# A change to a kernel

A Trainium2 kernel in raw Bass. Each change is traced through the code before it is run; then its result is given, and at the end why.

## The inputs

The reference program's inputs, by name, type and shape:

~~~text
x: float32 [3125, 128]
src: int32 [100000]
dst: int32 [100000]
L0_gnn_Wl0: float32 [128, 256]
L0_gnn_bl0: float32 [256]
L0_gnn_Wr0: float32 [128, 256]
L0_gnn_Wl1: float32 [256, 128]
L0_gnn_bl1: float32 [128]
L0_gnn_Wr1: float32 [256, 128]
L0_gnn_scale0: float32 []
L0_gnn_scale1: float32 []
L1_gnn_in_W: float32 [128, 128]
L1_gnn_in_b: float32 [128]
L1_gnn_dn_W: float32 [3, 128, 128]
L1_gnn_dn_b: float32 [3, 128]
L1_gnn_dn_g: float32 [3, 128]
L1_gnn_dn_beta: float32 [3, 128]
L1_gnn_pool_w: float32 [3, 128]
L1_gnn_bot_W: float32 [128, 128]
L1_gnn_bot_b: float32 [128]
L1_gnn_up_W: float32 [3, 256, 128]
L1_gnn_up_b: float32 [3, 128]
L1_gnn_up_g: float32 [3, 128]
L1_gnn_up_beta: float32 [3, 128]
L1_gnn_out_W: float32 [128, 128]
L1_gnn_out_b: float32 [128]
~~~

## The kernel

This version passes the check below. Parts that the changes do not touch are left out, as marked.

~~~python
from contextlib import ExitStack
import concourse.bass as bass
from concourse import mybir
ALU = mybir.AluOpType
ACT = mybir.ActivationFunctionType
AX = mybir.AxisListType
F32 = mybir.dt.float32
F16 = mybir.dt.float16
BF16 = mybir.dt.bfloat16
FP8 = mybir.dt.float8e4
I32 = mybir.dt.int32
U32 = mybir.dt.uint32
P = 128
NODES, FEAT, EDGES = 3125, 128, 100000
TILES = -(-NODES // P)
TAIL = NODES - (TILES - 1) * P
PAD = TILES * P
BLOCKS = 7
BLOCK = 448
COLS = BLOCKS * BLOCK
assert NODES <= COLS <= PAD
WIN = 8
WINDOWS = COLS // WIN
# ... lines 24 to 27 left out
GROUPS = 4
KEYS = TILES * WIN
CHUNK_DESTS = ((0, 6), (0, WIN), (5, WIN))
HOT_DESTS = ((0, 6), (2, WIN), (5, WIN))
LATE_WINDOWS = (NODES - 1) // WIN
BATCH = 8
# ... lines 34 to 40 stand in the diff
MOST = 15 * COUNT
BLOCK_BATCHES = BLOCK // (BATCH * WIN)
FIRST_SUMS = 4
# ... lines 44 to 50 stand in the diff
GEN_STEPS = EC + TILES
LASTS = EC // GRAIN
PACK = 4096
SUMS = [("agg", 0), ("agg", 1), ("agg", 2), ("deg", 0), ("agg", 3), ("agg", 4), ("deg", 1), ("agg", 5), ("deg", 2),
        ("agg", 6), ("deg", 3)] + [("agg", u) for u in range(7, 12)]
# ... lines 56 to 61 left out
FIRST_UNIT = 3
V_IN_B, V_DN_B, V_DN_G, V_DN_BETA, V_POOL, V_BOT_B, V_UP_B, V_UP_G, V_UP_BETA, V_OUT_B = 0, 1, 4, 7, 10, 13, 14, 17, 20, 23
# ... lines 64 to 67 left out
LEVEL_TILES = tuple(-(-n // P) for n in LAYOUT_NODES)
PITCH = (PAD,) + tuple(n + P for n in LAYOUT_NODES[1:])
SKIP_BLOCKS = (tuple((b * BLOCK, BLOCK) for b in range(BLOCKS)), ((0, 391), (391, 391), (782, 390), (1172, 390))) + (((0, 391), (391, 390)),) * 2
# ... lines 71 to 76 left out
TURN_BANKS = 3
NODE_MIDDLE = 1562.0
ROW = (PAD, 13 * P, 7 * P, 4 * P)
# ... lines 80 to 82 left out
def fours(tiles):
    return [(t, min(4, tiles - t)) for t in range(0, tiles, 4)]
def threes(tiles):
    return [(t, min(3, tiles - t)) for t in range(0, tiles, 3)]
# ... lines 87 to 110 left out
UNIT_SCALE = 8192.0
RSQRT_MAGIC = 1597463007.0
RSQRT_SCALE = 3.0 / 8.0
GROUPS4 = [(t, min(4, TILES - t)) for t in range(0, TILES, 4)]
# ... lines 115 to 127 left out
def gnn_kernel(nc, a, out):
    with ExitStack() as ctx:
# ... lines 130 to 148 left out
        parts, region3 = region34[:, 0:6400], region34[:, 6400:12800]
        ident = sb("ident", [P, P], F32)
# ... lines 151 to 156 left out
        nodebuf = sb("nodebuf", [P, PAD], F32)
# ... lines 158 to 179 left out
        tiny = sb("tiny", [P, 12, TILES], F32)
# ... lines 181 to 208 left out
        def tiles(ap):
            return ap.rearrange("p (t f) -> p t f", t=TILES)
# ... lines 211 to 215 left out
        h0t, agg0t = region2[:, 0:PAD], region2[:, PAD:2 * PAD]
        parts0 = parts[:, 0:3200].bitcast(F16).rearrange("p (t k f) -> p t k f", t=TILES, k=2)
# ... lines 218 to 295 left out
        psum = ctx.enter_context(nc.psum_tensor("psum", [P, 8, 512], F32))
# ... lines 297 to 304 left out
        gathered = [sem(f"gathered{g}") for g in range(GROUPS)]
# ... lines 306 to 310 left out
        pair_done = sem("pair_done")
        bank_free = sem("bank_free")
# ... lines 313 to 327 left out
        h0_ready = sem("h0_ready")
        h0_squared = sem("h0_squared")
        scaled0 = sem("scaled0")
        hi0_ready = sem("hi0_ready")
        parts0_ready = sem("parts0_ready")
        h0_turned = sem("h0_turned")
        h0t_ready = sem("h0t_ready")
# ... lines 335 to 421 left out
        gen_ids_ready = sem("gen_ids_ready")
        gen_hot_ready = sem("gen_hot_ready")
        skip_out = gen_used = sem("skip_out_or_gen_used")
        gen_summed = sem("gen_summed")
# ... lines 426 to 431 stand in the diff
        BOUND_TURN, FIT_TURN = 4, 12
        AGG_PASSES = ((0, 4), (4, 6), (6, BLOCKS))
        LN_PARTS = ((0, 14), (14, 20), (20, TILES))
        PROJECT_BANKS = (0, 1, 2, 3, 0, 1, 2, 3, 4, 5, 0, 1, 2)
# ... lines 436 to 459 left out
        X_ENDS = [tuple(sum(COL_BLOCKS[0][b1 - 1]) for _, b1 in PASSES[0]) if c[0] == "in" else () if c[0] == "out"
# ... lines 461 to 467 left out
        SKIP_PASSES = ((0, 0, 3, 0), (0, 3, 4, 7), (0, 4, BLOCKS, 0), (1, 0, 3, 0), (1, 3, 4, 3))
# ... lines 469 to 489 left out
        def src_block(level, m):
            at, words = gathered_src[level]
            return region12[:, at + m * words:at + (m + 1) * words]
        def dst_block(level, n):
            at, words = gathered_dst[level]
            return region12[:, at + n * words:at + (n + 1) * words]
        def up_block(level, t):
            at, words = up_block_at[level][t], ROW[level] // 4
            return region12[:, at:at + words]
        def skip_sizes(p):
            level, b0, b1, bank = SKIP_PASSES[p]
# ... lines 501 to 504 left out
        def turn_unit(level, u):
            e, halves = u % 2, half_units(level)
            k = (before(ACT_TURNS, level) if e == 0 else before(DVE_TURNS, level)) + u // 2
            bank = TURN_BANKS * e + k % TURN_BANKS
            if u < len(halves):
                g, d0, count, at, n = halves[u]
# ... lines 511 to 528 left out
        def load_x(eng, signal):
# ... lines 530 to 532 left out
            eng.dma_start(nodebuf[0:TAIL, whole:PAD], a["x"][whole:NODES, :]).then_inc(signal, DMA)
        @block.sync
        def _(sp):
# ... lines 536 to 554 left out
            sp.wait_ge(h0t_ready, len(GROUPS4))
# ... lines 556 to 558 left out
            def store_tiles(t0, t1):
                sp.dma_start(out[t0 * P:t1 * P, :].rearrange("(t p) f -> p t f", p=P),
                             nodebuf[:, t0 * P:t1 * P].rearrange("p (t f) -> p t f", f=FEAT)).then_inc(stored, DMA)
            def store_tail():
                sp.dma_start(out[whole:NODES, :], nodebuf[0:TAIL, whole:PAD]).then_inc(stored, DMA)
            with sp.If(general < 1):
# ... lines 565 to 573 left out
                sp.dma_start(xs_dram[0], nodebuf[:]).then_inc(xs_out, DMA)
# ... lines 575 to 600 left out
                sp.dma_start(nodebuf[:], xs_dram[0]).then_inc(xs_in, DMA)
# ... lines 602 to 607 left out
                sp.wait_ge(final_ready, len(GROUPS4))
                store_tail()
                sp.wait_ge(stored, (len(full_groups) + 1) * DMA)
            with sp.Else():
                load_x(sp, x_again)
                loaded = 0
                for i, (kind, level, slot, slots, norm) in enumerate(CONVS):
# ... lines 615 to 618 left out
                    if kind == "up":
                        sp.wait_ge(xs_out, DMA * 3)
                        sp.wait_ge(hw_ready, len(GROUPS4) * i)
# ... lines 622 to 634 left out
                sp.wait_ge(final_ready, len(GROUPS4))
# ... lines 636 to 639 left out
        def _(pool):
# ... lines 641 to 643 left out
            pool.memset(ident[:], 0.0).then_inc(pool_step, 1)
# ... lines 645 to 670 left out
            pool.tensor_copy(ident_h[:], ident[:]).then_inc(more_consts, 1)
# ... lines 672 to 718 left out
            with pool.Else():
# ... lines 720 to 730 left out
                for n, (what, which) in enumerate(SUMS):
# ... lines 732 to 753 left out
                    def self_loops(t):
                        pool.tensor_scalar(gen_hot, gen_cols, gen_nodes[:, t:t + 1], COUNT, ALU.is_equal, ALU.mult).then_inc(gen_hot_ready, 1)
# ... lines 756 to 772 left out
        def _(dve):
            steps = [0]
            def step(ins):
                ins.then_inc(dve_step, 1)
                steps[0] += 1
                dve.wait_ge(dve_step, steps[0])
# ... lines 779 to 792 left out
            def inverse_norms(inv, norm, squares_sum):
                half = tiny[:, 11, :]
                step(nc.vector.tensor_scalar(norm, squares_sum, 1e-30, None, ALU.max))
                rsqrt(inv, norm, half)
                step(nc.vector.tensor_scalar(inv, inv, 1e12, None, ALU.min))
                step(nc.vector.tensor_tensor(norm, squares_sum, inv, ALU.mult))
            def layernorm(src, to, junk, n):
# ... lines 800 to 802 left out
                nc.vector.tensor_tensor(tiles(src), tiles(src), per_node(total), ALU.add).then_inc(centered, 1)
                dve.wait_ge(centered, n)
                dve.wait_ge(squared, n - 1)
                step(nc.vector.tensor_reduce(total, tiles(junk), AX.X, ALU.add))
                step(nc.vector.tensor_scalar(total, total, 1.0 / FEAT, 1e-5, ALU.mult, ALU.add))
                rsqrt(inv, total, tiny[:, 11, :])
                return nc.vector.scalar_tensor_tensor(tiles(to), tiles(src), 0.0, per_node(inv), ALU.max, ALU.mult)
# ... lines 810 to 818 left out
            def fit_weights(i):
                _, _, slot, slots, _ = CONVS[i]
                fitted[0] += 1
                nc.vector.tensor_scalar(diag_fit, ident[:], fit[:, i:i + 1], None, ALU.mult).then_inc(diag_ready, 1)
# ... lines 823 to 827 left out
            nc.vector.memset(nodebuf[:, PAD - P:PAD], 0.0).then_inc(pads_zeroed, 1)
# ... lines 829 to 837 left out
            nc.vector.tensor_scalar(row_i[:].rearrange("p (g o) -> p g o", o=1), psum[:, 4:4 + GROUPS, 32:33], float(ROWS - 1), None, ALU.min).then_inc(rows_known, 1)
            dve.wait_ge(x_in, 2 * DMA)
            for t in range(TILES):
                last = nc.vector.bn_stats(stats[:, t, :], tiles(nodebuf[:])[:, t, :])
            step(last)
            shift, inv, ss, norm0, unit, apart, spread = (tiny[:, k, :] for k in (0, 1, 2, 3, 4, 5, 6))
# ... lines 844 to 851 left out
            def edge_keys(g):
                dve.wait_ge(gathered[g], DMA)
                low, high, dest = work[2 * (g % 2)].bitcast(I32), work[2 * (g % 2) + 1].bitcast(I32), edge_rows[:, g, :]
                loc = key_rows[:, g, :]
                nc.vector.tensor_scalar(low, edge_rows[:, g, :], P - 1, None, ALU.bitwise_and)
                nc.vector.tensor_scalar(high, edge_rows[:, g, :], 7, PACK // P - 1, ALU.logical_shift_right, ALU.bitwise_and)
                step(nc.vector.tensor_scalar(dest, edge_rows[:, g, :], 12, None, ALU.logical_shift_right))
# ... lines 859 to 871 stand in the diff
            dve.wait_ge(by_edge_ready, 2 * GROUPS)
            for r in range(2):
                nc.vector.memset(hot_key[:, r, 1, :, 0:HOT_DESTS[1][0] * TILES, :], 0.0)
            for b in range(BATCHES):
# ... lines 876 to 881 stand in the diff
                lo_of = by_edge[:, 0, b].rearrange("p c (j i) -> p (c j) i", i=2)
                nc.vector.tensor_tensor(hot_lo[:, r].rearrange("p c j n i -> p (c j) n i"),
                                        iota_lo[:].rearrange("p (o n) i -> p o n i", o=1).broadcast_to((P, CHUNKS * BATCH_PAIRS, P, 2)),
                                        lo_of.rearrange("p q (o i) -> p q o i", o=1).broadcast_to((P, CHUNKS * BATCH_PAIRS, P, 2)),
                                        ALU.is_equal).then_inc(hot_ready, 1)
                for c in range(CHUNKS):
                    k0, k1 = hot_keys(late)[c]
                    key_of = by_edge[:, 1, b, c].rearrange("p (j o i) -> p j o i", o=1, i=2)
                    nc.vector.tensor_tensor(hot_key[:, r, c, :, k0:k1, :],
                                            iota_key[:, k0:k1, :].rearrange("p (o n) i -> p o n i", o=1).broadcast_to((P, BATCH_PAIRS, k1 - k0, 2)),
                                            key_of.broadcast_to((P, BATCH_PAIRS, k1 - k0, 2)),
                                            ALU.is_equal).then_inc(hot_ready, 1)
            def count_uncovered():
                late, outside = missed[:, 0, :], missed[:, 1, :]
                last_batch, last_at = divmod(LATE_WINDOWS, BATCH)
# ... lines 897 to 915 left out
            def degrees(level, by_edges):
# ... lines 917 to 920 left out
                step(nc.vector.tensor_scalar(deg, psum[:, 7, 0:TILES], 1.0 / COUNT, 1.0, ALU.mult, ALU.max))
# ... lines 922 to 929 left out
            def blocks_of(unit, b0, b1, take):
                for b in range(b0, b1):
                    if b in (0, 4):
                        dve.wait_ge(agg_half, 2 * unit + (1 if b == 0 else 2))
                    take(b).then_inc(blocks_out, 1)
            def first_agg(to):
                return lambda b: nc.vector.tensor_scalar(to[:, b * BLOCK:(b + 1) * BLOCK], psum[:, b, 0:BLOCK],
                                                         1.0 / (UNIT_SCALE * COUNT), None, ALU.mult)
# ... lines 938 to 983 left out
            for n, i in enumerate(fixed):
                nc.vector.tensor_scalar(diag_fits[:, n, :], ident[:], fit[:, i:i + 1], None, ALU.mult).then_inc(diag_ready, 1)
            step(nc.vector.tensor_reduce(search[:, 16:17], uncovered[:], AX.X, ALU.add))
            dve.wait_ge(excess_ready, CHECKS)
            nc.vector.tensor_reduce(search[:, 17:18], excess[:], AX.X, ALU.add).then_inc(flag_sums_in, 1)
# ... lines 989 to 1123 left out
            def first_layer():
# ... lines 1125 to 1130 left out
                dve.sem_inc(blocks_out, BLOCKS)
                dve.wait_ge(w2_ready, 8 * DMA)
                factor, other, total = (tiny[:, k, :] for k in (1, 6, 7))
                unit, length, scaled = (tiny[:, k, :] for k in (4, 5, 2))
# ... lines 1135 to 1139 left out
                def unit_factors(n):
# ... lines 1141 to 1149 left out
                    v.tensor_scalar(scaled[:, t0:t1], scaled[:, t0:t1], 1e12, UNIT_SCALE, ALU.min, ALU.mult).then_inc(rns_ready, 1)
# ... lines 1151 to 1180 left out
            def layers(by_edges):
# ... lines 1182 to 1188 left out
                if by_edges:
# ... lines 1190 to 1200 left out
                    nc.vector.tensor_scalar(tiny[:, 4, :], tiny[:, 4, :], UNIT_SCALE, None, ALU.mult).then_inc(rns_ready, 1)
# ... lines 1202 to 1238 left out
                dve.wait_ge(h2t_ready, len(GROUPS4))
# ... lines 1240 to 1303 left out
                for i, (kind, level, slot, slots, norm) in enumerate(CONVS):
                    unit, v = FIRST_UNIT + i, nc.vector
# ... lines 1306 to 1308 left out
                    if i in UNSCALED:
                        step(v.tensor_reduce(bounds[:, slot:slot + 1], nodes_t, AX.X, ALU.max, apply_absolute_value=True))
                        v.tensor_scalar(abs_w.bitcast(I32), weights[:].bitcast(I32), 0x7FFFFFFF, None, ALU.bitwise_and).then_inc(abs_ready, 1)
                        dve.wait_ge(bound_ready, 2 + UNSCALED.index(i))
                        fit_powers(i, i + 1, psum[:, 7, 16 + i:17 + i])
                        fit_weights(i)
                    for t in range(TILES if i in POOLED else 0):
                        dve.wait_ge(hi_ready, TILES * i + t + 1)
                        v.scalar_tensor_tensor(parts0[:, t, 1, :], agg_t[:, t * P:(t + 1) * P], dcol[:, level, 0, t:t + 1],
                                               parts0[:, t, 0, :], ALU.mult, ALU.subtract).then_inc(lo_ready, 1)
# ... lines 1319 to 1334 left out
                    dve.wait_ge(blocks_out, BLOCKS * (unit + 1))
                    real = agg_t[:, 0:NODES] if level == 0 else agg_t[:, 0:COLS]
                    kept = k_all
                    if norm is None:
                        bias = vec({"in": V_IN_B, "bot": V_BOT_B, "out": V_OUT_B}[kind])
# ... lines 1340 to 1347 left out
                    else:
                        g, beta, bias = ((V_DN_G, V_DN_BETA, V_DN_B) if kind == "dn" else (V_UP_G, V_UP_BETA, V_UP_B))
# ... lines 1350 to 1381 left out
            def unet(add_x, scale_rows):
# ... lines 1383 to 1394 left out
                def turn(level):
                    for u in range(1, turns(level), 2):
                        e, k, bank, to, source = turn_unit(level, u)
# ... lines 1398 to 1403 left out
                        v.tensor_copy(to, source, saturate=False).then_inc(dve_turned, 1)
                def pick(level):
# ... lines 1406 to 1409 left out
                    at = search_at[level]
# ... lines 1411 to 1451 left out
                    def look(source, start, n):
# ... lines 1453 to 1456 left out
                        v.tensor_reduce(search[:, 16:16 + FAN], compare, AX.X, ALU.add).then_inc(totals_in, 1)
# ... lines 1458 to 1587 left out
                for i, (kind, level, slot, slots, norm) in enumerate(CONVS):
# ... lines 1589 to 1596 left out
                    if i == 5:
                        step(v.tensor_reduce(bounds[:, slot:slot + 1], level_x[3][:, 0:LAYOUT_NODES[3]], AX.X, ALU.max, apply_absolute_value=True))
                        v.tensor_scalar(abs_up.bitcast(I32), weights[:, slot:slot + 2, :].bitcast(I32), 0x7FFFFFFF, None, ALU.bitwise_and).then_inc(abs_ready, 1)
                        dve.wait_ge(bound_ready, 2 + UNSCALED.index(i))
# ... lines 1601 to 1604 left out
                    for t in range(n_src):
                        bank = 4 + t // 4 % 4
# ... lines 1607 to 1674 left out
                    if norm is not None:
                        normed += 1
                        g, beta, bias = ((V_DN_G, V_DN_BETA, V_DN_B) if kind == "dn" else (V_UP_G, V_UP_BETA, V_UP_B))
# ... lines 1678 to 1680 left out
                        v.tensor_scalar(total, mean, vec(bias + norm), None, ALU.add)
                        step(v.tensor_scalar(inv, variance, 1e-5, None, ALU.add))
                        v.tensor_scalar(minus_mean, total, -1.0, vec(bias + norm), ALU.mult, ALU.add)
# ... lines 1684 to 1695 left out
        def _(act):
# ... lines 1697 to 1699 left out
            act.dma_start(vec_rows[V_IN_B:V_IN_B + 1, :], row_of(a["L1_gnn_in_b"])).then_inc(weights_in, DMA)
            for row, name in ((V_DN_B, "dn_b"), (V_DN_G, "dn_g"), (V_DN_BETA, "dn_beta"), (V_POOL, "pool_w"),
                              (V_UP_B, "up_b"), (V_UP_G, "up_g"), (V_UP_BETA, "up_beta")):
                act.dma_start(vec_rows[row:row + 3, :], a["L1_gnn_" + name]).then_inc(weights_in, DMA)
# ... lines 1704 to 1719 stand in the diff
                    n = P // BATCH
                    nc.scalar.activation(by_edge[:, k, g * n:(g + 1) * n],
# ... lines 1722 to 1736 stand in the diff
                act.wait_ge(bank_free, BUILD_BANKS + c1 // (2 * WIN))
                if n == 0:
                    act.wait_ge(parts0_ready, 1)
                else:
                    act.wait_ge(excess_ready, n)
                nc.scalar.activation(excess_junk[:, :, 0:c1 - c0], adj_dests[:, :, c0:c1], ACT.Relu,
                                     bias=below_full[:], accum_out=excess[:, n:n + 1], saturate=False).then_inc(excess_ready, 1)
            def first_sums(b):
                act.wait_ge(sums0_done, b + 1)
                nc.scalar.activation(agg0t[:, b * BLOCK:(b + 1) * BLOCK], psum[:, 6 + b % 2, 0:BLOCK], ACT.Copy,
                                     scale=1.0 / (UNIT_SCALE * COUNT)).then_inc(sums0_out, 1)
            def sum_squares(b):
# ... lines 1749 to 1768 stand in the diff
            sum_squares(BLOCKS - 2)
            def general_first_layer():
                act.wait_ge(blocks_out, BLOCKS)
                act.wait_ge(agg_zeroed, 1)
                nc.scalar.activation(squares, agg0t, ACT.Square).then_inc(sq_ready, 1)
                for t in range(TILES):
                    act.wait_ge(proj_done, t + 1)
                    last = nc.scalar.activation(junk0[:, t, :], out0[:, t, :], ACT.Square, accum_out=tiny[:, 8, t:t + 1])
                last.then_inc(ss_ready, 1)
                act.wait_ge(rns_ready, 1)
                for t in range(TILES):
                    act.wait_ge(h1_ready, t // 2 + 1)
                    nc.scalar.activation(parts1[:, t, 0, :], out0[:, t, :], ACT.Copy, scale=tiny[:, 4, t:t + 1]).then_inc(hi1_ready, 1)
                    if t % 2 or t == TILES - 1:
# ... lines 1783 to 1785 left out
                        nc.scalar.activation(h1t[:, :, t0 * P:(t0 + n) * P],
                                             psum[:, g % 4, 0:2 * n * P].rearrange("p (m n) -> p m n", m=2), ACT.Copy).then_inc(h1t_ready, 1)
            def first_layer():
                def unit_rows(t):
                    nc.scalar.activation(out0[:, t, :], out0[:, t, :], ACT.Relu, scale=tiny[:, 4, t:t + 1]).then_inc(h1_ready, 1)
                    act.wait_ge(h1_ready, t + 1)
                    nc.scalar.activation(parts1[:, t, 0, :], out0[:, t, :], ACT.Copy, scale=tiny[:, 2, t:t + 1]).then_inc(hi1_ready, 1)
                def turned_rows(g):
                    t0, n = GROUPS2[g]
                    act.wait_ge(h1_turned, g + 1)
                    nc.scalar.activation(h1t[:, :, t0 * P:(t0 + n) * P],
                                         psum[:, 4 + g % 3, 0:2 * n * P].rearrange("p (m n) -> p m n", m=2), ACT.Copy).then_inc(h1t_ready, 1)
                ahead = ROW_PARTS[0][1]
                for t in range(TILES):
                    act.wait_ge(proj_done, t + 1)
                    last = nc.scalar.activation(junk0[:, t, :], out0[:, t, :], ACT.Square, accum_out=tiny[:, 8, t:t + 1])
# ... lines 1802 to 1818 left out
            def second_layer():
                act.wait_ge(blocks_out, 3 * BLOCKS)
                act.wait_ge(agg_zeroed, 3)
                nc.scalar.activation(squares1, agg1t, ACT.Square).then_inc(sq_ready, 1)
# ... lines 1823 to 1828 left out
                nc.scalar.activation(region1[:, 0:PAD], out1, ACT.Square).then_inc(squared, 1)
                for g, (t0, n) in enumerate(GROUPS4):
                    act.wait_ge(h2_turned, g + 1)
                    nc.scalar.activation(nodes_t[:, t0 * P:(t0 + n) * P], psum[:, g % 4, 0:n * P], ACT.Copy).then_inc(h2t_ready, 1)
            act.wait_ge(flag_ready, 1)
            general = act.value_load(flag[0:1, 0:1], min_val=0, max_val=1)
            with act.If(general < 1):
# ... lines 1836 to 1839 left out
                for b in range(BLOCKS):
                    act.wait_ge(blocks_out, BLOCKS + b + 1)
                    nc.scalar.activation(agg_squares[:, b * BLOCK:(b + 1) * BLOCK], agg1t[:, 0, b * BLOCK:(b + 1) * BLOCK], ACT.Square).then_inc(sq_ready, 1)
                def block_squares():
                    for b in range(*AGG_PASSES[0]):
# ... lines 1845 to 1847 left out
                        nc.scalar.activation(new_squares[:, b % 3, :], agg1t[:, 1, b * BLOCK:(b + 1) * BLOCK], ACT.Square).then_inc(sq_ready, 1)
                def take_blocks(n):
                    act.wait_ge(agg_half, 4 + n + 1)
                    for b in range(*AGG_PASSES[n]):
                        act.wait_ge(squares_added, b - 2)
                        nc.scalar.activation(new_squares[:, b % 3, :], psum[:, b, 0:BLOCK], ACT.Square, scale=1.0 / (UNIT_SCALE * COUNT)).then_inc(sq_ready, 1)
                        nc.scalar.activation(agg1t[:, 1, b * BLOCK:(b + 1) * BLOCK], psum[:, b, 0:BLOCK], ACT.Copy,
                                             scale=1.0 / (UNIT_SCALE * COUNT)).then_inc(blocks_out, 1)
# ... lines 1856 to 1866 left out
                def second_rows(n, t0, t1):
                    act.wait_ge(rns_ready, len(ROW_PARTS) + n + 1)
                    for t in range(t0, t1):
                        last = nc.scalar.activation(tiles(out1)[:, t, :], tiles(nodebuf[:])[:, t, :], ACT.Relu, bias=tiny[:, 9, t:t + 1],
                                                    scale=tiny[:, 4, t:t + 1])
                        if t % 4 == 3 or t == TILES - 1:
                            last.then_inc(h2_ready, 1)
                def keep_turned(g):
                    t0, n = GROUPS4[g]
                    act.wait_ge(h2_turned, g + 1)
                    nc.scalar.activation(nodes_t[:, t0 * P:(t0 + n) * P], psum[:, TURN_BANKS_2[g], 0:n * P], ACT.Copy).then_inc(h2t_ready, 1)
# ... lines 1878 to 1892 left out
                def skip_high(level):
                    for g, (t0, n) in enumerate(threes(LEVEL_TILES[level])):
                        act.wait_ge(*((score_ready, g + 1) if level == 0 else (skip_kept, SKIP_GROUPS[1])))
                        for t in range(t0, t0 + n):
                            source = scored_group(0, g, n)[:, t - t0, 0:P] if level == 0 else skip_raw[:, t * P:(t + 1) * P]
                            copy(skip_parts[level][:, t, 0, :], source, scale=dcol[:, level, 0, t:t + 1]).then_inc(skip_hi, 1)
                def take_skip(p):
                    level, b0, b1, bank = SKIP_PASSES[p]
                    to = skip_stage if p < 2 else skip_total[level]
                    act.wait_ge(skip_summed, p + 1)
                    for b in range(b0, b1):
                        c0, width = SKIP_BLOCKS[level][b]
                        copy(to[:, c0:c0 + width], psum[:, bank + b - b0, 0:width], scale=unfit[:, SKIP_CONV[level]:SKIP_CONV[level] + 1]).then_inc(skip_out, 1)
                normed = 0
                for i, (kind, level, slot, slots, norm) in enumerate(CONVS):
                    n_tiles = LEVEL_TILES[level]
                    x, agg = level_x[level], level_agg[kind, level]
                    if i in POOLED:
# ... lines 1911 to 1922 left out
                        for u in range(0, turns(below) if below < PACKINGS else 0, 2):
                            e, k, bank, to, source = turn_unit(below, u)
# ... lines 1925 to 1934 left out
                            copy(to, source, saturate=False).then_inc(act_turned, 1)
# ... lines 1936 to 1943 left out
                    for t in range(C_TILES[i]):
# ... lines 1945 to 1960 left out
                        copy(level_parts[level][:, t, 0, :], source, scale=d_src[:, t:t + 1]).then_inc(hi_ready, 1)
# ... lines 1962 to 1966 left out
                    if norm is not None:
                        normed += 1
                        act.wait_ge(coef_ready, normed)
                        for c0, c1 in zip((0,) + X_ENDS[i], X_ENDS[i]):
                            nc.scalar.activation(x[:, c0:c1], agg[:, c0:c1], ACT.Relu, bias=bn[:, 7:8], scale=bn[:, 3:4]).then_inc(xt_ready, 1)
            with act.Else():
                first_sums(BLOCKS - 1)
# ... lines 1974 to 1976 left out
                for i, (kind, level, slot, slots, norm) in enumerate(CONVS):
                    if i in POOLED:
                        for g, (t0, n) in enumerate(GROUPS4):
                            act.wait_ge(hw_ready, len(GROUPS4) * i + g + 1)
                            nc.scalar.activation(agg_t[:, t0 * P:(t0 + n) * P], psum[:, g, 0:n * P], ACT.Copy).then_inc(hw_kept, 1)
                        act.wait_ge(hw_kept, len(GROUPS4) * (POOLED.index(i) + 1))
                        act.wait_ge(dk_ready, level + 1)
                        for t in range(TILES):
                            nc.scalar.activation(parts0[:, t, 0, :], agg_t[:, t * P:(t + 1) * P], ACT.Copy,
                                                 scale=dcol[:, level, 0, t:t + 1]).then_inc(hi_ready, 1)
                    for t in range(TILES if i not in POOLED else 0):
                        act.wait_ge(hw_ready, len(GROUPS4) * i + t // 4 + 1)
                        nc.scalar.activation(parts0[:, t, 0, :], psum[:, 4 + t // 4 % 4, (t % 4) * P:(t % 4 + 1) * P], ACT.Copy,
                                             scale=dcol[:, level, 0, t:t + 1]).then_inc(hi_ready, 1)
                    if norm is not None:
                        normed += 1
                        for h, (c0, c1) in enumerate(halves(level)):
                            act.wait_ge(v_centered, 2 * normed - 1 + h)
                            nc.scalar.activation(squares[:, c0:c1], agg_t[:, c0:c1], ACT.Square, accum_out=bn[:, 5 + h:6 + h]).then_inc(v_squared, 1)
# ... lines 1996 to 1999 left out
                        for h, (c0, c1) in enumerate(halves(level)):
                            nc.scalar.activation(nodes_t[:, c0:c1], agg_t[:, c0:c1], ACT.Relu, bias=vecs[:, beta:beta + 1],
                                                 scale=bn[:, 3:4]).then_inc(relu_done, 1)
        def input_bound(pe, i, bank, rows=None):
            _, _, slot, slots, _ = CONVS[i]
            for k in range(slots):
                last = pe.matmul(psum[:, bank, 16 + i:17 + i], (abs_w[:, slot + k, :] if rows is None else rows[:, k, :]), bounds[:, slot + k:slot + k + 1],
# ... lines 2007 to 2012 left out
        def _(pe):
            pe.wait_ge(more_consts, 2)
            for c in range(LASTS):
                pe.wait_ge(windows_compared, c + 1)
                for g in range(GROUPS):
# ... lines 2018 to 2021 left out
            for g in range(GROUPS):
                pe.wait_ge(keyed, g + 1)
                for k, rows in enumerate((lo_rows, key_rows)):
                    if g >= 2:
                        pe.wait_ge(by_edge_ready, 2 * (g - 2) + k + 1)
                    for c in range(CHUNKS):
                        last = pe.transpose(psum[:, 2 * (g % 2) + k, c * P:(c + 1) * P], rows[:, g, c * P:(c + 1) * P], ident[:])
# ... lines 2029 to 2042 stand in the diff
                    pe.wait_ge(bank_free, BUILD_BANKS + block_pairs * (b + 1))
                    if b == 0:
                        pe.wait_ge(parts0_ready, 1)
                    if b >= 2:
                        pe.wait_ge(sums0_out, b - 1)
                for n in range(n0, n1):
                    t, k = n // 2, n % 2
                    last = pe.matmul(psum[:, 6 + b % 2, 0:BLOCK], parts0[:, t, k, :],
                                     adj[:, t * PAD + b * BLOCK:t * PAD + (b + 1) * BLOCK], start=(n == 0), stop=(n == 2 * TILES - 1))
                if n1 == 2 * TILES:
                    last.then_inc(sums0_done, 1)
# ... lines 2054 to 2062 left out
            for q in range(PAIRS):
                b, j = q // BATCH_PAIRS, q % BATCH_PAIRS
# ... lines 2065 to 2067 left out
                pe.wait_ge(bank_free, q + 1)
                for i in range(2):
                    for n, c in enumerate((1, 0, 2)):
                        k0, k1 = chunk_keys(q)[c]
                        pe.matmul(psum[:, q % BUILD_BANKS, i * KEYS + k0:i * KEYS + k1], hot_lo[:, r, c, j, :, i],
                                         hot_key[:, r, c, j, k0:k1, i], start=(n == 0), stop=False)
                    t, at = divmod(WIN * (2 * q + i), P)
# ... lines 2075 to 2080 stand in the diff
                    sums = b * 2 * TILES + SUMS_PER_PAIR * (at + 1)
                if q in NORM_PAIRS:
                    n = NORM_PAIRS.index(q)
                    if n == 0:
                        pe.wait_ge(sums0_out, 4)
# ... lines 2086 to 2091 stand in the diff
                def products(lhs, k_rows, begin, end):
                    for k in range(len(lhs)):
                        for b in range(BLOCKS):
                            last = pe.matmul(psum[:, b, 0:BLOCK], lhs[k], gen_hot[0:k_rows, b * BLOCK:(b + 1) * BLOCK],
                                             start=begin and k == 0, stop=end and k == len(lhs) - 1)
# ... lines 2097 to 2107 left out
            def edge_aggregate(unit, weight, ready, first, products=None):
                for g in range(3, len(GROUPS4) if products else 0):
                    products(g)
                if unit > 0:
                    pe.wait_ge(blocks_out, BLOCKS * unit)
                if ready is not None:
                    pe.wait_ge(ready, first + TILES - 1)
                m = P if unit == 2 else 0
                width = 256 if unit in (1, 2) else P
                general_sum(SUMS.index(("agg", unit)), lambda t: [weight(t, k) for k in range(2)],
                            [gen_rows[0:EP, k * width + m:k * width + m + P] for k in range(2)])
                pe.wait_ge(gen_used, (SUMS.index(("agg", unit)) + 1) * GEN_STEPS)
                pe.sem_inc(agg_half, 2)
            def fast_aggregate(unit, weight, ready, first, products=None, between=None):
                for half, (b0, b1) in enumerate(((0, 4), (4, BLOCKS))):
                    if unit > 0:
                        pe.wait_ge(blocks_out, BLOCKS * (unit - 1) + (4 if half == 0 else BLOCKS))
                    if between and half == 1:
                        pe.wait_ge(h1t_ready, len(GROUPS2))
                    for t in range(TILES):
                        if half == 0 and ready is not None:
                            pe.wait_ge(ready, first + t)
                            if products and t % 4 == 1 and t // 4 + 3 < len(GROUPS4):
# ... lines 2131 to 2155 left out
            def degree_sums(level):
# ... lines 2157 to 2159 left out
                else:
                    pe.wait_ge(hw_kept, len(GROUPS4) * level)
# ... lines 2162 to 2165 left out
                pe.sem_inc(gen_summed, 1)
# ... lines 2167 to 2170 left out
            def turn_degrees(level):
                pe.wait_ge(dk_ready, level + 1)
                pe.transpose(psum[0:2 * TILES, 7, P:2 * P], dcol[:, level].rearrange("p v t -> p (v t)"), ident[:]).then_inc(dk_turned, 1)
# ... lines 2174 to 2179 left out
            pe.wait_ge(bank_free, BUILD_BANKS + PAIRS)
# ... lines 2181 to 2263 left out
            def first_layer():
# ... lines 2265 to 2284 left out
                pe.sem_inc(agg_half, 2)
# ... lines 2286 to 2290 left out
            def layers(by_edges):
# ... lines 2292 to 2334 left out
                for i, (kind, level, slot, slots, norm) in enumerate(CONVS):
                    if i == 0:
                        pe.wait_ge(h2t_ready, len(GROUPS4))
# ... lines 2338 to 2425 left out
            def skip_sums(p, n0, n1):
                level, b0, b1, bank = SKIP_PASSES[p]
# ... lines 2428 to 2456 left out
            def pack(level, below, b_tiles, n_tiles, groups):
# ... lines 2458 to 2494 left out
                for u in range(turns(below)):
                    e, k, bank, _, _ = turn_unit(below, u)
# ... lines 2497 to 2506 left out
                    if e == 0 and u // 2 < TURN_BANKS:
                        pe.wait_ge(skip_out, (0 if below == 0 else SKIP_OUT[1]) + bank + 1)
                    if u < len(halves):
# ... lines 2510 to 2512 left out
                        for d in range(d0, d0 + count):
                            for m in range(m0, m0 + n):
                                at = ((d - d0) * n + m - m0) * P
# ... lines 2516 to 2541 left out
            def unet():
# ... lines 2543 to 2546 left out
                for i, (kind, level, slot, slots, norm) in enumerate(CONVS):
# ... lines 2548 to 2601 left out
                    if i == LATE_SKIP_AT:
                        pe.wait_ge(xt_ready, whole)
                        pe.wait_ge(abs_ready, 2 + UNSCALED.index(i))
# ... lines 2605 to 2613 left out
                    def products(g):
# ... lines 2615 to 2623 left out
                        for t in range(t0, t0 + n):
                            at = psum[:, 4 + g % 4, (t - t0) * P:(t - t0 + 1) * P]
# ... lines 2626 to 2713 left out
~~~

## The check

Each version is built for the chip and then run in the instruction-level simulator with its race detector on. The run must end, and the outputs must be finite and agree with the reference within bounds. A version can fail by a data race, a semaphore race, a deadlock, NaN or inf, wrong values, a read of memory that it has not written, or a refusal by the build. The simulator fills memory that was never written with NaN and refuses most reads of bytes that still belong to an earlier tile.

## Change 1, to the kernel above

~~~diff
--- before.py
+++ after.py
@@ -34,7 +34,7 @@
 BATCHES = WINDOWS // BATCH
 PAIRS = WINDOWS // 2
 BATCH_PAIRS = BATCH // 2
-SPLIT_BATCH = 3
+NORM_BATCH, SPLIT_BATCH = 3, 7
 HOT_STEPS = 1 + CHUNKS
 BUILD_BANKS = 6
 COUNT = 0.125
@@ -44,7 +44,7 @@
 NORM_PAIRS = tuple(q for q in range(150, 172) if q % 3)[:14]
 SUMS_PER_PAIR = 2
 CHECKS = -(-BATCHES // 2)
-CHECK_LAG = 4
+CHECK_AT = tuple(max(2 * BATCH_PAIRS * (n + 1) + 3, 37 + 4 * n) for n in range(CHECKS))
 FITS = 7
 EP, EC = 125, 800
 DMA = 16
@@ -426,6 +426,11 @@
         gen_degrees_back = sem("gen_degrees_back")
         block = ctx.enter_context(nc.Block())
         N_WEIGHTS = 15
+        RECTIFIED = (0, 6, 9, 11, 12)
+        SQUARED_AT = 2
+        SCALED_AT, SCALED = (10, 12, 14), ((0, 13), (13, 19), (19, TILES))
+        HIGH_AT = 16
+        H0_AT = tuple(24 + 4 * g for g in range(len(GROUPS4)))
         OUT_GROUPS = ((0, 3), (3, 5), (5, 5), (5, len(GROUPS4)))
         OUT_TURN = 12
         OUT_BANKS = 4
@@ -859,13 +864,14 @@
                 nc.vector.tensor_copy(lo_rows[:, g, :], low)
                 step(nc.vector.tensor_scalar(loc, dest, win_base[:, g:g + 1], None, ALU.subtract))
                 nc.vector.scalar_tensor_tensor(loc, loc, float(TILES), high, ALU.mult, ALU.add).then_inc(keyed, 1)
+            def node_norms():
+                dve.wait_ge(h0_squared, 1)
+                step(nc.vector.tensor_reduce(ss, tiles(parts[:, 0:PAD]), AX.X, ALU.add))
+                inverse_norms(unit, norm0, ss)
+                nc.vector.tensor_scalar(unit, unit, UNIT_SCALE, None, ALU.mult).then_inc(scaled0, 1)
             dve.wait_ge(consts_ready, 11)
             for g in range(GROUPS):
                 edge_keys(g)
-            dve.wait_ge(h0_squared, 1)
-            step(nc.vector.tensor_reduce(ss, tiles(region3[:, 0:PAD]), AX.X, ALU.add))
-            inverse_norms(unit, norm0, ss)
-            nc.vector.tensor_scalar(unit, unit, UNIT_SCALE, None, ALU.mult).then_inc(scaled0, 1)
             dve.wait_ge(vec_turned, 1)
             step(nc.vector.tensor_copy(vecs[:], psum[:, 7, 0:V_ROWS]))
             nc.vector.tensor_copy(ident16[:], ident[:]).then_inc(ident16_ready, 1)
@@ -876,6 +882,8 @@
                 r, late = b % 2, b == BATCHES - 1
                 if b >= 2:
                     dve.wait_ge(pair_done, (b - 1) * BATCH_PAIRS)
+                if b == NORM_BATCH:
+                    node_norms()
                 if b == SPLIT_BATCH:
                     dve.wait_ge(hi0_ready, 1)
                     nc.vector.tensor_tensor(parts0[:, :, 1, :], tiles(region3[:, PAD:2 * PAD]), parts0[:, :, 0, :], ALU.subtract).then_inc(parts0_ready, 1)
@@ -1704,16 +1712,20 @@
             act.dma_start(vec_rows[V_BOT_B:V_BOT_B + 1, :], row_of(a["L1_gnn_bot_b"])).then_inc(weights_in, DMA)
             act.dma_start(vec_rows[V_OUT_B:V_OUT_B + 1, :], row_of(a["L1_gnn_out_b"])).then_inc(weights_in, DMA)
             act.wait_ge(centered, 1)
-            for t in range(TILES):
-                x = tiles(nodebuf[:])[:, t, :]
-                last = nc.scalar.activation(x, x, ACT.Relu, bias=tiny[:, 0, t:t + 1], scale=tiny[:, 1, t:t + 1])
-            last.then_inc(h0_ready, 1)
-            act.wait_ge(h0_ready, 1)
-            nc.scalar.activation(region3[:, 0:PAD], nodebuf[:], ACT.Square).then_inc(h0_squared, 1)
+            def rectify(t0, t1):
+                for t in range(t0, t1):
+                    x = tiles(nodebuf[:])[:, t, :]
+                    last = nc.scalar.activation(x, x, ACT.Relu, bias=tiny[:, 0, t:t + 1], scale=tiny[:, 1, t:t + 1])
+                if t1 == TILES:
+                    last.then_inc(h0_ready, 1)
+            def square_nodes():
+                act.wait_ge(h0_ready, 1)
+                nc.scalar.activation(parts[:, 0:PAD], nodebuf[:], ACT.Square).then_inc(h0_squared, 1)
             def scale_nodes(t0, t1):
                 for t in range(t0, t1):
                     last = nc.scalar.activation(tiles(region3[:, PAD:2 * PAD])[:, t, :], tiles(nodebuf[:])[:, t, :], ACT.Copy, scale=tiny[:, 4, t:t + 1])
-                last.then_inc(scaled0, 1)
+                if t1 == TILES:
+                    last.then_inc(scaled0, 1)
             def keep_edges(g):
                 for k in range(2):
                     act.wait_ge(turned, 2 * g + k + 1)
@@ -1722,15 +1734,17 @@
                                          psum[:, 2 * (g % 2) + k, 0:CHUNKS * P].rearrange("p (c b w) -> p b c w", c=CHUNKS, w=BATCH),
                                          ACT.Copy).then_inc(by_edge_ready, 1)
             for g in range(GROUPS):
+                rectify(*RECTIFIED[g:g + 2])
                 keep_edges(g)
-            for g, (t0, n) in enumerate(GROUPS4):
+            act.sem_inc(bank_free, BUILD_BANKS)
+            rectify(RECTIFIED[GROUPS], TILES)
+            def keep_h0(g):
+                t0, n = GROUPS4[g]
                 act.wait_ge(h0_turned, g + 1)
-                nc.scalar.activation(h0t[:, t0 * P:(t0 + n) * P], psum[:, 4 + g % 3, 0:n * P], ACT.Copy).then_inc(h0t_ready, 1)
-            act.wait_ge(scaled0, 1)
-            scale_nodes(0, TILES)
-            act.wait_ge(scaled0, 2)
-            nc.scalar.activation(parts0[:, :, 0, :], tiles(region3[:, PAD:2 * PAD]), ACT.Copy).then_inc(hi0_ready, 1)
-            act.sem_inc(bank_free, BUILD_BANKS)
+                nc.scalar.activation(h0t[:, t0 * P:(t0 + n) * P], psum[:, 7, 0:n * P], ACT.Copy).then_inc(h0t_ready, 1)
+            def high_halves():
+                act.wait_ge(scaled0, 2)
+                nc.scalar.activation(parts0[:, :, 0, :], tiles(region3[:, PAD:2 * PAD]), ACT.Copy).then_inc(hi0_ready, 1)
             adj_dests = adj[:, :].rearrange("p (t n) -> p t n", t=TILES)
             def count_excess(n):
                 c0, c1 = 2 * n * BATCH * WIN, min(2 * (n + 1) * BATCH * WIN, COLS)
@@ -1749,20 +1763,32 @@
                 c0, c1 = b * BLOCK, (b + 1) * BLOCK if b < BLOCKS - 1 else PAD
                 act.wait_ge(sums0_out, b + 1)
                 nc.scalar.activation(squares[:, c0:c1], agg0t[:, c0:c1], ACT.Square).then_inc(sq_ready, 1)
-            for q in range(PAIRS):
-                act.wait_ge(pair_done, q + 1)
-                nc.scalar.activation(adj_dests[:, :, 2 * WIN * q:2 * WIN * (q + 1)],
-                                     psum[:, q % BUILD_BANKS, 0:2 * KEYS].rearrange("p (j t) -> p t j", t=TILES),
-                                     ACT.Copy, scale=COUNT, saturate=False).then_inc(bank_free, 1)
-                b, at = divmod(q - 2 * BATCH_PAIRS * BLOCK_BATCHES - FIRST_SUMS, BATCH_PAIRS * BLOCK_BATCHES)
-                if b >= 0 and at == 0:
-                    first_sums(b)
-                if b >= 0 and at == 1:
-                    sum_squares(b)
-                n, at = divmod(q + 1 - 2 * BATCH_PAIRS - CHECK_LAG, 2 * BATCH_PAIRS)
-                if n >= 0 and at == 0:
-                    count_excess(n)
-                    checks = n + 1
+            checks = 0
+            for q0 in range(0, PAIRS, 2):
+                bank = q0 % BUILD_BANKS
+                act.wait_ge(pair_done, q0 + 2)
+                nc.scalar.activation(adj_dests[:, :, 2 * WIN * q0:2 * WIN * (q0 + 2)].rearrange("p t (b j) -> p t b j", b=2),
+                                     psum[:, bank:bank + 2, 0:2 * KEYS].rearrange("p b (j t) -> p t b j", t=TILES),
+                                     ACT.Copy, scale=COUNT, saturate=False).then_inc(bank_free, 2)
+                if q0 == SQUARED_AT:
+                    square_nodes()
+                if q0 in SCALED_AT:
+                    if q0 == SCALED_AT[0]:
+                        act.wait_ge(scaled0, 1)
+                    scale_nodes(*SCALED[SCALED_AT.index(q0)])
+                if q0 == HIGH_AT:
+                    high_halves()
+                if q0 in H0_AT:
+                    keep_h0(H0_AT.index(q0))
+                for q in range(q0, q0 + 2):
+                    b, at = divmod(q - 2 * BATCH_PAIRS * BLOCK_BATCHES - FIRST_SUMS, BATCH_PAIRS * BLOCK_BATCHES)
+                    if b >= 0 and at == 0:
+                        first_sums(b)
+                    if b >= 0 and at == 1:
+                        sum_squares(b)
+                    if q in CHECK_AT:
+                        count_excess(CHECK_AT.index(q))
+                        checks = CHECK_AT.index(q) + 1
             for n in range(checks, CHECKS):
                 count_excess(n)
             first_sums(BLOCKS - 2)
@@ -2029,14 +2055,15 @@
                     last.then_inc(turned, 1)
             pe.wait_ge(weights_in, N_WEIGHTS * DMA)
             pe.transpose(psum[:, 7, 0:V_ROWS], vec_rows, ident[0:V_ROWS, 0:V_ROWS]).then_inc(vec_turned, 1)
-            pe.wait_ge(h0_ready, 1)
-            for g, (t0, n) in enumerate(GROUPS4):
-                if g >= 3:
-                    pe.wait_ge(h0t_ready, g - 2)
+            def turn_h0(g):
+                t0, n = GROUPS4[g]
+                if g == 0:
+                    pe.wait_ge(h0_ready, 1)
+                if g > 0:
+                    pe.wait_ge(h0t_ready, g)
                 for t in range(t0, t0 + n):
-                    last = pe.transpose(psum[:, 4 + g % 3, (t - t0) * P:(t - t0 + 1) * P], nodebuf[:, t * P:(t + 1) * P], ident[:])
+                    last = pe.transpose(psum[:, 7, (t - t0) * P:(t - t0 + 1) * P], nodebuf[:, t * P:(t + 1) * P], ident[:])
                 last.then_inc(h0_turned, 1)
-            pe.wait_ge(h0t_ready, len(GROUPS4))
             block_pairs = BATCH_PAIRS * BLOCK_BATCHES
             def first_sums(b, n0, n1):
                 if n0 == 0:
@@ -2075,6 +2102,8 @@
                     loops = psum[:, q % BUILD_BANKS, i * KEYS:(i + 1) * KEYS].rearrange("p (j t) -> p j t", t=TILES)[:, :, t]
                     last = pe.matmul(loops, ident16[:], ident16[:, at:at + WIN], start=False, stop=True)
                 last.then_inc(pair_done, 1)
+                if q in H0_AT:
+                    turn_h0(H0_AT.index(q))
                 b, at = divmod(q - block_pairs - FIRST_SUMS, block_pairs)
                 if b >= 0 and at < TILES:
                     first_sums(b, SUMS_PER_PAIR * at, SUMS_PER_PAIR * (at + 1))
@@ -2086,6 +2115,7 @@
                     norm = sum_norms(n, n + 1)
                     if n == len(NORM_PAIRS) - 1:
                         norm.then_inc(norm_ready, 1)
+            pe.wait_ge(h0t_ready, len(GROUPS4))
             first_sums(BLOCKS - 2, sums - (BLOCKS - 2) * 2 * TILES, 2 * TILES)
             def general_sum(n, weight, rows):
                 first = n * GEN_STEPS
~~~

### Trace

1. Hunks in order.
- Constants: `SPLIT_BATCH` 3 to 7, new `NORM_BATCH = 3`, `CHECK_LAG` becomes `CHECK_AT`.
- Schedule constants `RECTIFIED`, `SQUARED_AT`, `SCALED_AT`, `SCALED`, `HIGH_AT`, `H0_AT` are added.
- Vector: the h0 norm moves into `node_norms()` at batch 3 and reads `parts[:, 0:PAD]` instead of `region3[:, 0:PAD]`.
- Scalar: rectify is cut up between `keep_edges`. Squares go to `parts`. `sem_inc(bank_free, 6)` comes earlier. h0t copies come from bank 7.
- Scalar pair loop: two banks per ACTIVATE, `bank_free` +2, with the h0 work hung on chosen pairs.
- Tensor: `turn_h0(g)` inside the pair loop on bank 7, and a final `h0t_ready` wait after it.

2. Numbers: TILES 25, PAD 3200, BATCHES 49, PAIRS 196, BATCH_PAIRS 4, block_pairs 28, KEYS 200, GROUPS4 has 7 entries, CHECKS 25. `H0_AT` is 24, 28, ..., 48. All values of `H0_AT`, `SCALED_AT`, `HIGH_AT` and `SQUARED_AT` are even, so `q0` meets each of them.

3. Rectify coverage. The calls give (0,6), (6,9), (9,11), (11,12), then (12,25). All 25 tiles are covered once, and `h0_ready` is raised only by the last. ACT completes in FIFO order, so that increment covers the earlier tiles.

4. Does `act.sem_inc(bank_free, BUILD_BANKS)` fire while `keep_edges(3)` still reads banks 2 and 3? It can, since a sequencer update does not wait for the engine. Pair 0 and later also consume `hot_lo`/`hot_key`, which Vector writes only after `dve.wait_ge(by_edge_ready, 2 * GROUPS)`. That count of 8 is attached to the copies themselves. The `hot_ready` wait on Tensor falls in the left-out lines 2065 to 2067, untouched by the diff. Banks 4 and 5 were read by `row_i` before `rows_known`, far earlier on Vector.

5. Pair drain. For q0=0 it reads banks 0:2, for q0=2 banks 2:4, for q0=4 banks 4:6; q0=194 has bank 194%6=2. The source is 400 columns per bank, viewed as (j=16, t=25) and permuted to p t b j = 128,25,2,16. The destination is 32 columns at 16·q0, split (b j), the same shape. Pair q0 lands at 16·q0 and q0+1 at 16·q0+16, as before. Three free dims also appear in the `keep_edges` source, `p b c w`. The Trainium skill says one instruction may read several PSUM banks on trn2, so the operand is legal.

6. Bank reuse. Tensor waits `bank_free >= q+1`. q=5 needs 6, the initial value. q=6 (bank 0) needs 7 and gets 8 after pairs 0 and 1. q=7 needs 8 and has it. q=195 needs 196, reached by 6+190 when q0=188 drains, which covers pair 189, the last user of bank 3. The final value is 6+196=202, equal to `BUILD_BANKS + PAIRS`. No write meets an undrained bank. ACT waits `pair_done` q0+2, at most two pairs beyond what is drained, and six banks allow that.

7. Norm chain, checked for a cycle. ACT at q0=2 needs pair 3 (batch 0), then squares. Vector at b=3 waits `pair_done` 8, then `h0_squared`, then raises `scaled0` to 1. ACT at q0=10 needs pair 11 (batch 2, already compared) and `scaled0` 1. Slices (0,13), (13,19), (19,25) cover 25 tiles, and `scaled0` reaches 2 only after the last. q0=16 waits 2 and writes the high halves. Vector at b=7 waits `pair_done` 24 and `hi0_ready`; ACT reaches q0=16 with pair 17 (batch 4). Every wait looks backwards. The ACT increment of `scaled0` follows its own wait for 1, so neither wait is ambiguous.

8. Squares in `parts[:, 0:PAD]`: this is exactly the memory of `parts0` (3200 fp32 words = 25·2·128 halves). Could the high halves overwrite squares that Vector still reduces? Vector reads them under a `step`, then the `scaled0` increment, and ACT waits for it before scaling. The low halves are written by Vector itself, later. What held the area earlier is not printed. The old high-half write came before any pair, after `scaled0`, and the new first write comes after `pair_done` 4, with more ordering behind it. Leaving `region3[:, 0:PAD]` also removes any overlap with buffers built in batches 0 to 2.

9. h0 reads. Square waits `h0_ready`, and scaling follows on the same engine after that wait. `turn_h0(0)` waits `h0_ready`. Tiny rows 0 and 1 are read by the late `rectify(12, 25)`; the printed Vector lines before `h0_squared` write neither (edge keys use `work`, and norms write 2, 3, 4, 11 after the wait). Lines 844 to 851 run before or around `centered` and are not visible.

10. Bank 7. `vec_turned` data is copied to `vecs` under `step` before Vector builds the hot rows, so the write at q=24 follows that read. Group g>0 waits `h0t_ready` g, so each overwrite follows the copy. Cycle test at q=28: it needs `keep_h0(0)`, which ACT runs at q0=24 after pair 25 and `h0_turned` 1, both earlier on Tensor. The last group, at q=48, has one tile.

11. Does `first_sums(1)` collide on bank 7? It starts at q=60 and waits `bank_free` 6+56=62, given by the drain at q0=54. That drain follows `keep_h0(6)` at q0=48 in ACT's FIFO. `start=(n == 0)` opens a fresh group. Block 0 starts at q=32 in bank 6, which h0 no longer uses. It waits `bank_free` 34 and `parts0_ready`, which comes ahead of the batch 7 compares in Vector order. All closed.

12. Scalar first sums: 60+28b, so q0=60, 88, ..., 172, with Tensor finishing block b at 56+28b. `sum_squares` now follows at once and waits `sums0_out`. Block 2 on Tensor at q=88 needs `sums0_out` 1 from q0=60. Norm pair 151 needs 4, from q0=144.

13. `CHECK_AT`: 37, 41, ..., 61, then 67, 75, ..., 195, 203. Entry 23 (195) runs at q0=194 and entry 24 falls to the tail loop, since `checks`=24. Entry 0 needs `bank_free` 14 and `parts0_ready`, both past. Entry 23 needs 198 and the stream gives 202. Might `excess_junk` overlap `nodebuf`, which Tensor reads until q=48? Its location is left out; the wait for `parts0_ready` shows that what it must outlive is the split's input.

14. Later users: SP's `h0t_ready` wait of 7 is now met near q=48. It cannot feed `weights_in`, since the older Tensor code waited for those before turning h0. The final Tensor wait for 7 guards `h0t`.

15. No fault is visible. The riskiest new access is bank 7 shared by `vecs`, h0 and the odd blocks, closed by `pe.wait_ge(h0t_ready, g)` and the `bank_free` 62 wait. The residue is unprinted aliasing of `excess_junk` and early `parts` users. The forecast is a pass.

Verdict before the run: it passes the check (chance of passing: 82 in 100).

### Result

The version passed the check. It also gave the right result on a Trainium2 chip.

## Why change 1 passed

A near version failed with a data race:

~~~text
PsumBankConflict: PSUM bank conflict (core 0): Activation READ(psum) and the earlier PE WRITE(psum) both use PSUM bank 6, partitions 0-31, and nothing orders them: the earlier instruction is PE instruction #423 and engine Activation is only synchronized with PE instructions through #411.
Prior Instruction I-9957 :  PE Matmult out=[dt.float32@psum_set+3072:[[4096, 128], [1, 448]]] in=[dt.float8e4@adj_set+6400:[[80000, 128], [1, 448]], dt.float16@region34_set+640:[[25600, 128], [1, 128]]] start_tensor_calc=False stop_tensor_calc=False tile_size=(128, 128) tile_position=(0, 0) 
[cut]
~~~

From that version to this one:

~~~diff
--- before.py
+++ after.py
@@ -1742,5 +1742,5 @@
                 t0, n = GROUPS4[g]
                 act.wait_ge(h0_turned, g + 1)
-                nc.scalar.activation(h0t[:, t0 * P:(t0 + n) * P], psum[:, 6 + g % 2, 0:n * P], ACT.Copy).then_inc(h0t_ready, 1)
+                nc.scalar.activation(h0t[:, t0 * P:(t0 + n) * P], psum[:, 7, 0:n * P], ACT.Copy).then_inc(h0t_ready, 1)
             def high_halves():
                 act.wait_ge(scaled0, 2)
@@ -2060,8 +2060,8 @@
                 if g == 0:
                     pe.wait_ge(h0_ready, 1)
-                if g >= 2:
-                    pe.wait_ge(h0t_ready, g - 1)
+                if g > 0:
+                    pe.wait_ge(h0t_ready, g)
                 for t in range(t0, t0 + n):
-                    last = pe.transpose(psum[:, 6 + g % 2, (t - t0) * P:(t - t0 + 1) * P], nodebuf[:, t * P:(t + 1) * P], ident[:])
+                    last = pe.transpose(psum[:, 7, (t - t0) * P:(t - t0 + 1) * P], nodebuf[:, t * P:(t + 1) * P], ident[:])
                 last.then_inc(h0_turned, 1)
             block_pairs = BATCH_PAIRS * BLOCK_BATCHES
~~~

The easiest place to break is the PSUM bank that carries the h0 transposes, which now run between pairs, next to the first sums. `H0_AT` is 24, 28, ..., 48. `first_sums(0, ...)` writes bank 6 from q=32 and ends at q=56. All seven h0 groups now use bank 7, as in `psum[:, 7, 0:n * P]`, and `pe.wait_ge(h0t_ready, g)` holds each overwrite until the previous copy. The first sum in bank 7 starts at q=60 behind `bank_free` 6+56=62. The drain at q0=54 gives that count, after `keep_h0(6)` at q0=48 in ACT's FIFO.

The near version used `6 + g % 2`, so group 2, turned after pair 32, shared bank 6 with block 0. ACT copies it after `pair_done` 34. The message's write has source offsets 6400 and 640, which is t=2, k=1, the sixth product, issued after pair 34. Counting from pair 33's last matmul as #411 gives two products, eight matmuls of pair 34 and two more: #423. The read is thus very likely `keep_h0(2)`. `h0t_ready` guarded only the next h0 transposes, not the sums. The rule is in the message and in the Trainium skill's PSUM page: two engines on one bank and quadrant must be ordered, whatever the addresses.

The trace in hindsight. Steps 10 and 11 decided it: they follow bank 7 through all seven groups, and step 11 notes that h0 no longer uses bank 6 when block 0 starts. Recounted: `bank_free` 34 for block 0 and 62 for block 1, the latter given by the drain at q0=54. Steps 4, 8, 9 and 13 rested partly on left-out lines: the `hot_ready` wait, earlier users of `parts`, the Vector lines before `centered`, and the place of `excess_junk`. Step 13's reading of the `parts0_ready` wait was a guess about intent. The simulator pass shows no race there under its rules, and the chip run gave the right result.

To carry over. When transposes and their evacuation move into a loop where another accumulation already runs, list the loop indices at which each PSUM bank is written and read, and check that a wait orders the copy against the other accumulation, not only against the next transpose.
